# Buffer-reuse synchronisation in the attention output path and in the FFN output stores

A Trainium2 kernel in raw Bass, reviewed for correctness before it was run.

## The reference

~~~python
import numpy as np
import jax
import jax.numpy as jnp
def _softmax(x, axis=-1):
    return jax.nn.softmax(x, axis=axis)
def _gelu(x):
    return jax.nn.gelu(x, approximate=True)
def _silu(x):
    return jax.nn.silu(x)
def _sigmoid(x):
    return jax.nn.sigmoid(x)
def _layernorm(x, axis=-1, eps=1e-05):
    m = jnp.mean(x, axis=axis, keepdims=True)
    v = jnp.var(x, axis=axis, keepdims=True)
    return (x - m) / jnp.sqrt(v + eps)
def _scatter_add(tgt, idx, src, axis=0):
    return tgt.at[idx].add(src)
def _segment_sum(src, seg, n):
    return jax.ops.segment_sum(src, seg, n)
kernel_name = 'mk_decoder_preln_d1_seqx_r8_ffeecb'
def setup_inputs(seed: int=0):
    np.random.seed(seed)
    _w = jnp.asarray
    def _rec_inputs():
        import jax
        import jax.numpy as jnp
        _rk = jax.random.key(seed)
        x = -0.0002928 + 1 * jax.random.normal(jax.random.fold_in(_rk, 1), (8, 256, 128), jnp.float32)
        _lenS = 256 - jax.random.randint(jax.random.fold_in(_rk, 7), (8,), 0, max(1, 256 // 4) + 1, jnp.int32)
        _lenS2 = 256 - jax.random.randint(jax.random.fold_in(_rk, 8), (8,), 0, max(1, 256 // 4) + 1, jnp.int32)
        _ctx_1024P = jax.random.normal(jax.random.fold_in(_rk, 11), (8, 16, 128), jnp.float32)
        _ctx_1024c = jax.random.dirichlet(jax.random.fold_in(_rk, 511), 0.3 * jnp.ones((16,), jnp.float32), (8, 256))
        _ctx_1024t = jnp.einsum('bsk,bkd->bsd', _ctx_1024c, _ctx_1024P)
        _ctx_1024t = _ctx_1024t * jax.lax.rsqrt(jnp.mean(jnp.square(_ctx_1024t)) + 1e-12) * 0.953939
        ctx_1024 = -1.39393e-06 + 0.999914 * (_ctx_1024t + 0.3 * jax.random.normal(jax.random.fold_in(_rk, 611), (8, 256, 128), jnp.float32))
        _validS = jnp.arange(256)[None, :] < _lenS[:, None]
        _validS2 = jnp.arange(256)[None, :] < _lenS2[:, None]
        _causal = jnp.tril(jnp.ones((256, 256), dtype=bool))
        mask_BxS2_bf1 = jnp.ones((8, 256), dtype=bool)
        return (x, ctx_1024, mask_BxS2_bf1)
    x, ctx_1024, mask_BxS2_bf1 = _rec_inputs()
    def _L0_attn_setup():
        import jax, jax.numpy as jnp
        import numpy as np
        B, S, D = (1, 512, 128)
        H, W = (16, 64)
        HD = D // H
        key = jax.random.key(seed)
        k1, k2, k3 = jax.random.split(key, 3)
        x = jax.random.normal(k1, (B, S, D), dtype=jnp.float32)
        w_qkv = jax.random.normal(k2, (D, 3 * D), dtype=jnp.float32) * 0.02
        w_out = jax.random.normal(k3, (D, D), dtype=jnp.float32) * 0.02
        return {'x': x, 'w_qkv': w_qkv, 'w_out': w_out}
    _L0_attn_all = _L0_attn_setup()
    _L0_attn_in = {k: v for k, v in _L0_attn_all.items() if k in ('w_qkv', 'w_out')}
    del _L0_attn_all
    def _L0_xattn_setup():
        import jax, jax.numpy as jnp
        import numpy as np
        N_HEADS = 16
        D_MODEL = 128
        HEAD_DIM = D_MODEL // N_HEADS
        MASK_FILL = -100000000.0
        def _split_heads(x):
            B, S, _ = x.shape
            return x.reshape(B, S, N_HEADS, HEAD_DIM).transpose(0, 2, 1, 3)
        key = jax.random.key(seed)
        ks = jax.random.split(key, 12)
        B, L, P = (2, 256, 256)
        s = 1.0 / np.sqrt(D_MODEL).astype(np.float32)
        inp = {'q': jax.random.normal(ks[0], (B, L, D_MODEL), dtype=jnp.float32), 'k': jax.random.normal(ks[1], (B, P, D_MODEL), dtype=jnp.float32), 'v': jax.random.normal(ks[2], (B, P, D_MODEL), dtype=jnp.float32), 'attention_mask': jnp.ones((B, P), dtype=bool), 'Wq': jax.random.normal(ks[3], (D_MODEL, D_MODEL), dtype=jnp.float32) * s, 'bq': jnp.zeros((D_MODEL,), dtype=jnp.float32), 'Wk': jax.random.normal(ks[4], (D_MODEL, D_MODEL), dtype=jnp.float32) * s, 'bk': jnp.zeros((D_MODEL,), dtype=jnp.float32), 'Wv': jax.random.normal(ks[5], (D_MODEL, D_MODEL), dtype=jnp.float32) * s, 'bv': jnp.zeros((D_MODEL,), dtype=jnp.float32), 'Wo': jax.random.normal(ks[6], (D_MODEL, D_MODEL), dtype=jnp.float32) * s, 'bo': jnp.zeros((D_MODEL,), dtype=jnp.float32)}
        return inp
    _L0_xattn_all = _L0_xattn_setup()
    _L0_xattn_in = {k: v for k, v in _L0_xattn_all.items() if k in ('Wq', 'bq', 'Wk', 'bk', 'Wv', 'bv', 'Wo', 'bo')}
    del _L0_xattn_all
    def _L0_ffn_setup():
        import jax, jax.numpy as jnp
        import numpy as np
        B, S, D_MODEL, D_HIDDEN = (4, 256, 128, 512)
        def act_quant(x):
            scale = 127.0 / jnp.clip(jnp.max(jnp.abs(x), axis=-1, keepdims=True), 1e-05)
            return jnp.clip(jnp.round(x * scale), -128, 127) / scale
        def weight_quant(w):
            scale = 1.0 / jnp.clip(jnp.mean(jnp.abs(w)), 1e-05)
            return jnp.clip(jnp.round(w * scale), -1, 1) / scale
        def bit_linear(x, w):
            xq = x + jax.lax.stop_gradient(act_quant(x) - x)
            wq = w + jax.lax.stop_gradient(weight_quant(w) - w)
            return jnp.einsum('bsd,hd->bsh', xq, wq)
        def depthwise_conv1d(x_bcl, w, b):
            y = jax.lax.conv_general_dilated(x_bcl, w, window_strides=(1,), padding=[(1, 1)], dimension_numbers=('NCH', 'OIH', 'NCH'), feature_group_count=x_bcl.shape[1])
            return y + b[None, :, None]
        key = jax.random.key(seed)
        ks = jax.random.split(key, 5)
        lim1 = 1.0 / np.sqrt(D_MODEL)
        lim2 = 1.0 / np.sqrt(D_HIDDEN)
        limc = 1.0 / np.sqrt(3.0)
        return {'x': jax.random.normal(ks[0], (B, S, D_MODEL), dtype=jnp.float32), 'w1': jax.random.uniform(ks[1], (D_HIDDEN, D_MODEL), jnp.float32, -lim1, lim1), 'conv_w': jax.random.uniform(ks[2], (D_HIDDEN, 1, 3), jnp.float32, -limc, limc), 'conv_b': jax.random.uniform(ks[3], (D_HIDDEN,), jnp.float32, -limc, limc), 'w2': jax.random.uniform(ks[4], (D_MODEL, D_HIDDEN), jnp.float32, -lim2, lim2)}
    _L0_ffn_all = _L0_ffn_setup()
    _L0_ffn_in = {k: v for k, v in _L0_ffn_all.items() if k in ('w1', 'conv_w', 'conv_b', 'w2')}
    del _L0_ffn_all
    return {'x': x, 'ctx_1024': ctx_1024, 'mask_BxS2_bf1': mask_BxS2_bf1, 'L0_attn_w_qkv': _L0_attn_in['w_qkv'], 'L0_attn_w_out': _L0_attn_in['w_out'], 'L0_xattn_Wq': _L0_xattn_in['Wq'], 'L0_xattn_bq': _L0_xattn_in['bq'], 'L0_xattn_Wk': _L0_xattn_in['Wk'], 'L0_xattn_bk': _L0_xattn_in['bk'], 'L0_xattn_Wv': _L0_xattn_in['Wv'], 'L0_xattn_bv': _L0_xattn_in['bv'], 'L0_xattn_Wo': _L0_xattn_in['Wo'], 'L0_xattn_bo': _L0_xattn_in['bo'], 'L0_ffn_w1': _L0_ffn_in['w1'], 'L0_ffn_conv_w': _L0_ffn_in['conv_w'], 'L0_ffn_conv_b': _L0_ffn_in['conv_b'], 'L0_ffn_w2': _L0_ffn_in['w2']}
def reference(x, ctx_1024, mask_BxS2_bf1, L0_attn_w_qkv, L0_attn_w_out, L0_xattn_Wq, L0_xattn_bq, L0_xattn_Wk, L0_xattn_bk, L0_xattn_Wv, L0_xattn_bv, L0_xattn_Wo, L0_xattn_bo, L0_ffn_w1, L0_ffn_conv_w, L0_ffn_conv_b, L0_ffn_w2):
    import jax
    import jax.numpy as jnp
    def _L0_attn_ref(x, w_qkv, w_out):
        import jax, jax.numpy as jnp
        import numpy as np
        B, S, D = (1, 512, 128)
        H, W = (16, 64)
        HD = D // H
        b, s, d = x.shape
        qkv = x @ w_qkv
        q, k, v = jnp.split(qkv, 3, axis=-1)
        to_heads = lambda t: t.reshape(b, s, H, HD).transpose(0, 2, 1, 3)
        q, k, v = map(to_heads, (q, k, v))
        C = s // W
        qc = q.reshape(b, H, C, W, HD)
        kc = k.reshape(b, H, C, W, HD)
        vc = v.reshape(b, H, C, W, HD)
        zero = jnp.zeros_like(kc[:, :, :1])
        k_prev = jnp.concatenate([zero, kc[:, :, :-1]], axis=2)
        v_prev = jnp.concatenate([jnp.zeros_like(vc[:, :, :1]), vc[:, :, :-1]], axis=2)
        kcat = jnp.concatenate([k_prev, kc], axis=3)
        vcat = jnp.concatenate([v_prev, vc], axis=3)
        scores = jnp.einsum('bhcqd,bhckd->bhcqk', qc, kcat) / HD ** 0.5
        wq = jnp.arange(W)
        jk = jnp.arange(2 * W)
        ci = jnp.arange(C)
        causal = wq[:, None] + W >= jk[None, :]
        valid = ci[:, None, None] * W + jk[None, None, :] - W >= 0
        mask = causal[None] & valid
        scores = jnp.where(mask[None, None], scores, -jnp.inf)
        attn = jax.nn.softmax(scores, axis=-1)
        out = jnp.einsum('bhcqk,bhckd->bhcqd', attn, vcat)
        out = out.reshape(b, H, s, HD).transpose(0, 2, 1, 3).reshape(b, s, d)
        return out @ w_out
    def _L0_xattn_ref(q, k, v, attention_mask, Wq, bq, Wk, bk, Wv, bv, Wo, bo):
        import jax, jax.numpy as jnp
        import numpy as np
        N_HEADS = 16
        D_MODEL = 128
        HEAD_DIM = D_MODEL // N_HEADS
        MASK_FILL = -100000000.0
        def _split_heads(x):
            B, S, _ = x.shape
            return x.reshape(B, S, N_HEADS, HEAD_DIM).transpose(0, 2, 1, 3)
        qm = _split_heads(q @ Wq.T + bq)
        km = _split_heads(k @ Wk.T + bk)
        vm = _split_heads(v @ Wv.T + bv)
        scores = jnp.einsum('bnlh,bnph->bnlp', qm, km) / np.sqrt(HEAD_DIM).astype(np.float32)
        mask = attention_mask[:, None, None, :]
        scores = jnp.where(mask, scores, MASK_FILL)
        attn = jax.nn.softmax(scores, axis=-1)
        out = jnp.einsum('bnlp,bnph->bnlh', attn, vm)
        B, _, L, _ = out.shape
        out = out.transpose(0, 2, 1, 3).reshape(B, L, D_MODEL)
        return out @ Wo.T + bo
    def _L0_ffn_ref(x, w1, conv_w, conv_b, w2):
        import jax, jax.numpy as jnp
        import numpy as np
        B, S, D_MODEL, D_HIDDEN = (4, 256, 128, 512)
        def act_quant(x):
            scale = 127.0 / jnp.clip(jnp.max(jnp.abs(x), axis=-1, keepdims=True), 1e-05)
            return jnp.clip(jnp.round(x * scale), -128, 127) / scale
        def weight_quant(w):
            scale = 1.0 / jnp.clip(jnp.mean(jnp.abs(w)), 1e-05)
            return jnp.clip(jnp.round(w * scale), -1, 1) / scale
        def bit_linear(x, w):
            xq = x + jax.lax.stop_gradient(act_quant(x) - x)
            wq = w + jax.lax.stop_gradient(weight_quant(w) - w)
            return jnp.einsum('bsd,hd->bsh', xq, wq)
        def depthwise_conv1d(x_bcl, w, b):
            y = jax.lax.conv_general_dilated(x_bcl, w, window_strides=(1,), padding=[(1, 1)], dimension_numbers=('NCH', 'OIH', 'NCH'), feature_group_count=x_bcl.shape[1])
            return y + b[None, :, None]
        h = bit_linear(x, w1)
        h = depthwise_conv1d(h.transpose(0, 2, 1), conv_w, conv_b)
        h = h.transpose(0, 2, 1)
        h = jax.nn.silu(h)
        return bit_linear(h, w2)
    x = x + _L0_attn_ref(_layernorm(x, axis=-1), L0_attn_w_qkv, L0_attn_w_out)
    x = x + _L0_xattn_ref(_layernorm(x, axis=-1), ctx_1024, ctx_1024, mask_BxS2_bf1, L0_xattn_Wq, L0_xattn_bq, L0_xattn_Wk, L0_xattn_bk, L0_xattn_Wv, L0_xattn_bv, L0_xattn_Wo, L0_xattn_bo)
    x = x + _L0_ffn_ref(_layernorm(x, axis=-1), L0_ffn_w1, L0_ffn_conv_w, L0_ffn_conv_b, L0_ffn_w2)
    return x
_drawn_inputs = setup_inputs
def setup_inputs(seed=0):
    import zlib
    import numpy as np
    out = dict(_drawn_inputs(seed))
    spreads = {'L0_xattn_bq': (0.0, 0.399),
     'L0_xattn_bk': (0.0, 0.8),
     'L0_xattn_bv': (0.0, 0.1),
     'L0_xattn_bo': (0.0, 0.1)}
    factors = {'L0_attn_w_qkv': 7.703, 'L0_attn_w_out': 7.564}
    for name, (base, spread) in spreads.items():
        noise = np.random.default_rng([zlib.crc32(name.encode()), seed]).standard_normal(out[name].shape)
        drawn = base * np.exp(spread * noise) if base else spread * noise
        out[name] = jnp.asarray(drawn.astype(out[name].dtype))
    for name, factor in factors.items():
        out[name] = (out[name] * factor).astype(out[name].dtype)
    return out
~~~

## The kernel before

This version passed the check below.

Parts that the change does not touch are left out, as marked.

~~~python
from contextlib import ExitStack
import concourse.bass as bass
from concourse import mybir
F32 = mybir.dt.float32
BF16 = mybir.dt.bfloat16
U32 = mybir.dt.uint32
ACT = mybir.ActivationFunctionType
ALU = mybir.AluOpType
AX = mybir.AxisListType
P = 128
B, S, D = 8, 256, 128
TPB = S // P
H, HD = 16, 8
W = 64
CH = S // W
FH = 512
NB = FH // P
PAIRS = H // 2
SLOT = 64
MROW = 48
SETS = H // 4
VW = 32
SCALE = float(HD) ** -0.5
MASKED = -1.0e30
EPS = 1e-5
ROUND = 1.5 * 2.0 ** 23
QMAX = 127.0
TINY = 1e-5
RING = (6, 7)
Q_HIGH, Q_MID, Q_LOW = (0, 2, 3), (1, 4, 2), 3
K_HIGH, K_MID, K_LOW = (1, 1, 3), (0, 5, 2), 4
def decoder_kernel(nc, x, ctx_in, w_qkv, w_out, wq, bq, wk, bk, wv, bv, wo, bo, w1, conv_w, conv_b, w2, mask_in, out):
    with ExitStack() as ctx:
        def sb(name, shape, dt=F32):
            return ctx.enter_context(nc.sbuf_tensor(name, shape, dt))
        def sem(name):
            return ctx.enter_context(nc.semaphore(name))
        X = sb("X", [P, (B + 1) * TPB, D])
        CTX = sb("CTX", [P, (B + 1) * TPB, D])
        ps = ctx.enter_context(nc.psum_tensor("ps", [P, 8, 512], F32))
# ... lines 41 to 66 left out
        QT = sb("QT", [P, 2, PAIRS, S], BF16)
        KT = sb("KT", [P, 2, PAIRS, W + S], BF16)
        V = sb("V", [P, 2, CH, H, VW])
# ... lines 70 to 97 left out
        with nc.Block() as block:
            @block.sync
            def _(sp):
                for i in range(2):
                    n = B * TPB // 2
                    sp.dma_start(X[:, n * i:n * (i + 1), :],
                                 x.rearrange("b (t p) d -> p (b t) d", p=P)[:, n * i:n * (i + 1), :]).then_inc(x_in[i], 16)
                sp.dma_start(wqkv_sb[:], w_qkv).then_inc(w_in, 16)
                sp.dma_start(wout_sb[:], w_out).then_inc(w_in, 16)
                for i, (m, v) in enumerate(((wq, bq), (wk, bk), (wv, bv), (wo, bo))):
                    sp.dma_start(wraw[:, i, :], m).then_inc(w_in, 16)
                    sp.dma_start(brow[:, i, :], v.rearrange("(a d) -> a d", a=1)).then_inc(w_in, 16)
                sp.dma_start(CTX[:, 0:B * TPB, :], ctx_in.rearrange("b (t p) d -> p (b t) d", p=P)).then_inc(c_in, 16)
                sp.dma_start(mask_i[:], mask_in.rearrange("b (t p) -> (b t) p", p=P)).then_inc(m_in, 16)
            @block.scalar
            def _(act):
# ... lines 114 to 204 left out
        def wait_apart(eng, *waits):
            waits = [(s_, v_ if isinstance(v_, int) else eng.to_reg(v_)) for s_, v_ in waits]
            eng.wait_ge(s_pc, 1)
            for s_, v_ in waits:
                eng.wait_ge(s_, v_)
        def attention(cross):
            NS = 8 if cross else CH
            NM = 16 if cross else 8
# ... lines 213 to 224 left out
            ot_ps, rden_done, o_norm = sem(n + "o_turned"), sem(n + "rden"), sem(n + "o_normed")
            oT_ps, oT_sb = sem(n + "oT_turned"), sem(n + "oT")
            y_ps, y_done = sem(n + "y"), sem(n + "residual")
            def ring(stage, dt=F32):
                return bank(RING[stage % 2], dt)
            def heads(ap):
                return ap.rearrange("p (g c) -> p g c", c=HD)
            def pe_program(pe):
                def x_turn(b, p, free):
                    pe.wait_ge(normed, b + 1)
                    for s_, v_ in free:
                        pe.wait_ge(s_, v_)
                    for t in range(TPB):
                        last = nc.tensor.transpose(ring(10)[:, t * P:(t + 1) * P], xn[:, p, t, :], identf[:])
# ... lines 239 to 242 left out
                def qk_project(b, p, free):
                    pe.wait_ge(xT_sb, b + 1)
                    for s_, v_ in free:
                        pe.wait_ge(s_, v_)
                    for i in range(2):
                        for t in range(TPB):
                            o = ring(11)[:, (i * TPB + t) * D:(i * TPB + t + 1) * D]
                            if cross:
                                src = (xnT[:, p, W + t * P:W + (t + 1) * P], cT[:, p, t * P:(t + 1) * P])[i]
                                nc.tensor.matmul(o, src, wT[:, i, :], start=True, stop=False)
                                last = nc.tensor.matmul(o, ones[0:1, :], brow[:, i, :], start=False, stop=True)
                            else:
                                last = nc.tensor.matmul(o, xnT[:, p, W + t * P:W + (t + 1) * P],
                                                        wqkv_sb[:, i * D:(i + 1) * D], start=True, stop=True)
                    last.then_inc(qk_ps, 1)
                def stack_turn(b, p, i, free):
                    for s_, v_ in free:
                        pe.wait_ge(s_, v_)
                    if i == 0:
                        pe.wait_ge(highs, 2 * b + 2)
# ... lines 263 to 271 left out
                def v_project(b, p, free):
                    for s_, v_ in free:
                        pe.wait_ge(s_, v_)
                    pe.wait_ge(xT_sb, b + 1)
                    if cross:
                        for t in range(TPB):
                            o = ring(4)[:, t * D:(t + 1) * D]
                            nc.tensor.matmul(o, cT[:, p, t * P:(t + 1) * P], wT[:, 2, :], start=True, stop=False)
                            last = nc.tensor.matmul(o, ones[0:1, :], brow[:, 2, :], start=False, stop=True)
                    else:
                        for c in range(CH):
# ... lines 283 to 285 left out
                def max_scores(b, p, i):
# ... lines 287 to 289 left out
                    mb = bank(4 + i % 2)
                    if not (isinstance(b, int) and b == 0 and i < 2):
                        pe.wait_ge(m_max, NM * b + i - 1)
                    if cross:
# ... lines 294 to 298 left out
                    else:
                        t, j, pr0 = i // 4, i // 2 % 2, 4 * (i % 2)
                        nc.tensor.matmul(mb, identb[:], mask_q[:, t:t + 1, :].to_broadcast([P, 4, P]),
                                         start=True, stop=False, skip_group_check=True)
                        for u in range(4):
                            pr = pr0 + u
                            for cc in range(2):
                                k0 = W * (2 * t + cc)
                                last = nc.tensor.matmul(
                                    mb[W * cc:W * cc + W, u * P:(u + 1) * P],
                                    QT[64 * j:64 * j + 32, p, pr, k0:k0 + W],
                                    KT[64 * j:64 * j + 32, p, pr, k0:k0 + P],
                                    start=False, stop=(u == 3), skip_group_check=True)
                    last.then_inc(m_ps, 1)
                def max_turn(b, p, free):
                    pe.wait_ge(m_max, NM * b + NM)
                    for s_, v_ in free:
                        pe.wait_ge(s_, v_)
                    for t in range(TPB):
                        last = nc.tensor.transpose(ring(13, BF16)[0:H, t * P:(t + 1) * P], negm[:, t, :], identb[:])
                    last.then_inc(mT_ps, 1)
                def scores(b, p, g):
                    if g == 0:
                        pe.wait_ge(m_row, 32 * b + 32)
                    if not (isinstance(b, int) and b == 0 and g < 2):
                        pe.wait_ge(s_exp, NS * b + g - 1)
                    for half_ in range(2):
# ... lines 326 to 332 left out
                        else:
                            nc.tensor.matmul(o, identb[:], mask_k[:, min(g, 1):min(g, 1) + 1, :].to_broadcast([P, 8, W]),
                                             start=True, stop=False, skip_group_check=True)
                            for u in range(8):
                                r = 64 * half_
                                last = nc.tensor.matmul(o[:, u * W:(u + 1) * W],
                                                        KT[r:r + 64, p, u, W * g:W * g + P],
                                                        QT[r:r + 64, p, u, W * g:W * g + W],
                                                        start=False, stop=(u == 7), skip_group_check=True)
                    last.then_inc(s_ps, 1)
                def pv(b, p, i, free):
                    if i % 2 == 0:
                        for s_, v_ in free:
                            pe.wait_ge(s_, v_)
                    o = ring(9 if i < 2 else 12)
                    if i == 0:
# ... lines 349 to 368 left out
                def o_turn(b, t, free):
                    pe.wait_ge(o_done, 2 * b + 2)
                    for s_, v_ in free:
                        pe.wait_ge(s_, v_)
                    for st in range(SETS):
                        if cross:
# ... lines 375 to 379 left out
                def oT_turn(b, free):
                    pe.wait_ge(o_norm, 2 * b + 2)
                    for s_, v_ in free:
                        pe.wait_ge(s_, v_)
                    for t in range(TPB):
                        last = nc.tensor.transpose(ring(7)[:, t * P:(t + 1) * P], o_tok[:, t, :], identf[:])
                    last.then_inc(oT_ps, 1)
                def project(b, free):
                    pe.wait_ge(oT_sb, b + 1)
                    for s_, v_ in free:
                        pe.wait_ge(s_, v_)
                    for t in range(TPB):
                        o = ring(8)[:, t * D:(t + 1) * D]
                        last = nc.tensor.matmul(o, oT[:, t * P:(t + 1) * P], wT[:, 3, :] if cross else wout_sb[:],
                                                start=True, stop=not cross)
                        if cross:
                            last = nc.tensor.matmul(o, ones[0:1, :], brow[:, 3, :], start=False, stop=True)
                    last.then_inc(y_ps, 1)
                def step(b, p, fin, nxt):
                    q = 1 - p
                    first = isinstance(b, int) and b == 0
                    if nxt:
                        stack_turn(b + 1, q, 0, [(xT_sb, b + 2)] + ([] if first else [(o_done, 2 * b)]))
# ... lines 403 to 454 left out
                qk_project(0, 0, [])
                for i in range(4):
                    stack_turn(0, 0, i, ([(xT_sb, 1)], [(rest_done, 1)], [(qT_sb, 1)], [(kT_sb, 1)])[i])
                v_project(0, 0, [(qT_sb, 2)])
                x_turn(1, 1, [(v_sb, 1)])
                qk_project(1, 1, [(kT_sb, 2)])
                for i in range(NM):
                    max_scores(0, 0, i)
                max_turn(0, 0, [(rest_done, 2)])
                step(0, 0, False, True)
                with pe.Fori(0, (B - 2) // 2) as k:
                    step(2 * k + 1, 1, True, True)
                    step(2 * k + 2, 0, True, True)
                step(B - 1, 1, True, False)
                o_turn(B - 1, 0, [])
                o_turn(B - 1, 1, [])
                oT_turn(B - 1, [])
                project(B - 1, [])
            def act_program(act):
                def x_copy(b, p):
                    act.wait_ge(xT_ps, b + 1)
                    if not (isinstance(b, int) and b < 2):
                        act.wait_ge(v_ps, b - 1)
                    if cross:
                        nc.scalar.copy(cT[:, p, :], ring(10)[:, S:2 * S])
                    nc.scalar.copy(xnT[:, p, W:W + S], ring(10)[:, 0:S]).then_inc(xT_sb, 1)
                def high_copy(b):
                    act.wait_ge(qk_ps, b + 1)
                    if not (isinstance(b, int) and b == 0):
                        act.wait_ge(highs, 2 * b)
                    nc.scalar.copy(high[:].rearrange("p a g c -> p (a g c)"), ring(11)).then_inc(high_done, 1)
                def q_copy(b, p, t):
                    act.wait_ge(st_ps, 4 * b + 2 * t + 1)
                    if t == 0 and not (isinstance(b, int) and b < 2):
                        act.wait_ge(s_ps, NS * (b - 1))
                    nc.scalar.copy(QT[:, p, :, t * P:(t + 1) * P],
                                   ring(2 * t, BF16).rearrange("p (r s) -> p r s", s=P)).then_inc(qT_sb, 1)
                def v_copy(b, p):
                    act.wait_ge(v_ps, b + 1)
                    if not (isinstance(b, int) and b < 2):
                        act.wait_ge(pv_ps, 4 * (b - 1))
                    nw = TPB if cross else CH
                    nc.scalar.copy(V[:, p, 0:nw, :, 0:HD], ring(4)[:, 0:nw * D].rearrange("p (w h c) -> p w h c", w=nw, c=HD)).then_inc(v_sb, 1)
                def exp(b, g):
                    act.wait_ge(s_ps, NS * b + g + 1)
                    if not (isinstance(b, int) and b == 0):
                        act.wait_ge(pv_ps, 4 * (b - 1) + (g // 2 if cross else g) + 1)
                    k = 2 * (g % 2)
                    nc.scalar.activation(probs[:, g, :], ps[:, k:k + 2, :].rearrange("p a n -> p (a n)"), ACT.Exp,
                                         scale=SCALE).then_inc(s_exp, 1)
                def o_copy(b, i):
                    act.wait_ge(pv_ps, 4 * b + 2 * i + 2)
                    if not (isinstance(b, int) and b == 0):
                        act.wait_ge(ot_ps, 2 * b)
                    nc.scalar.copy(o_sb[:, i, :], ring(9 if i == 0 else 12)).then_inc(o_done, 1)
                def m_copy(b):
                    act.wait_ge(mT_ps, b + 1)
                    if not (isinstance(b, int) and b == 0):
                        act.wait_ge(m_row, 32 * b)
                    nc.scalar.copy(mT[:], ring(13, BF16)[0:H, 0:S]).then_inc(mT_sb, 1)
                def oT_copy(b):
                    act.wait_ge(oT_ps, b + 1)
                    if not (isinstance(b, int) and b == 0):
                        act.wait_ge(y_ps, b)
                    nc.scalar.copy(oT[:], ring(7)[:, 0:S]).then_inc(oT_sb, 1)
                def step(b, p, fin, nxt):
                    q = 1 - p
                    if nxt:
                        q_copy(b + 1, q, 0)
                        q_copy(b + 1, q, 1)
                    exp(b, 0)
                    if nxt:
                        v_copy(b + 1, q)
                    exp(b, 1)
                    if cross:
                        exp(b, 2)
                    if fin:
                        oT_copy(b - 1)
                    if cross:
                        exp(b, 3)
                    exp(b, 4 if cross else 2)
                    o_copy(b, 0)
                    exp(b, 5 if cross else 3)
                    if nxt:
                        x_copy(b + 2, p)
                    if cross:
                        exp(b, 6)
                    if nxt:
                        high_copy(b + 2)
                    if cross:
                        exp(b, 7)
                    o_copy(b, 1)
                    if nxt:
                        m_copy(b + 1)
                x_copy(0, 0)
                high_copy(0)
                q_copy(0, 0, 0)
                q_copy(0, 0, 1)
                v_copy(0, 0)
                x_copy(1, 1)
                high_copy(1)
                m_copy(0)
                step(0, 0, False, True)
                with act.Fori(0, (B - 2) // 2) as k:
                    step(2 * k + 1, 1, True, True)
                    step(2 * k + 2, 0, True, True)
                step(B - 1, 1, True, False)
                oT_copy(B - 1)
            def vec_program(v):
                def x_stats(b, p):
                    if not (isinstance(b, int) and b < 2):
                        v.wait_ge(normed, b - 1)
                    for t in range(TPB):
                        nc.vector.bn_stats(bnst[:, p, t, :], tile_at(X, b, t)).then_inc(stats1, 1)
                    for t in range(TPB):
                        wait_apart(v, (stats1, 2 * b + t + 1))
                        nc.vector.bn_aggr(mv[:, p, t, :], bnst[:, p, t, :]).then_inc(stats, 1)
                def rest_make(b):
                    v.wait_ge(high_done, b + 1)
                    if not (isinstance(b, int) and b == 0):
                        v.wait_ge(low_done, 2 * b)
                    nc.vector.tensor_tensor(rest[:].rearrange("p a g c -> p (a g c)"), ring(11),
                                            high[:].rearrange("p a g c -> p (a g c)"), ALU.subtract).then_inc(rest_done, 1)
                def high_stack(b):
                    if not (isinstance(b, int) and b == 0):
                        v.wait_ge(st_ps, 4 * b)
                    for i, (stack, (first, by, count)) in enumerate(((q_stack, Q_HIGH), (k_stack, K_HIGH))):
                        dst = slots(stack, first, by, count)
                        nc.vector.tensor_copy(dst, repeated(high[:, i], count)).then_inc(highs, 1)
                def k_copy(b, p, t):
                    v.wait_ge(st_ps, 4 * b + 2 * t + 2)
                    if t == 0 and not (isinstance(b, int) and b < 2):
                        v.wait_ge(s_ps, NS * (b - 1))
                    nc.vector.tensor_copy(KT[:, p, :, W + t * P:W + (t + 1) * P],
                                          ring(2 * t + 1, BF16).rearrange("p (r s) -> p r s", s=P)).then_inc(kT_sb, 1)
                def max_take(b, i):
                    v.wait_ge(m_ps, NM * b + i + 1)
                    if i == 0 and not (isinstance(b, int) and b == 0):
                        v.wait_ge(mT_ps, b)
                    if cross:
                        t, j, pr0 = i % 2, i // 2 % 2, 2 * (i // 4)
                        o = negm[:, t, j * PAIRS + pr0:j * PAIRS + pr0 + 2]
                        src = bank(4 + i % 2).rearrange("p (r s) -> p r s", r=2)
                    else:
                        t, j, pr0 = i // 4, i // 2 % 2, 4 * (i % 2)
                        o = negm[:, t, j * PAIRS + pr0:j * PAIRS + pr0 + 4]
                        src = bank(4 + i % 2).rearrange("p (r s) -> p r s", r=4)
                    nc.vector.tensor_reduce(o, src, AX.X, ALU.max, negate=True).then_inc(m_max, 1)
                def norm(b, t):
                    v.wait_ge(ot_ps, 2 * b + t + 1)
                    src = ring(5 + t).rearrange("p (h c) -> p h c", c=VW)
                    if t == 0 and not (isinstance(b, int) and b == 0):
                        v.wait_ge(oT_ps, b)
                    nc.vector.reciprocal(rden[:, t, :], src[:, :, HD]).then_inc(rden_done, 1)
                    v.wait_ge(rden_done, 2 * b + t + 1)
                    nc.vector.tensor_tensor(heads(o_tok[:, t, :]), src[:, :, 0:HD],
                                            rden[:, t, :].unsqueeze(2).to_broadcast([P, H, HD]), ALU.mult).then_inc(o_norm, 1)
                def residual(b):
                    v.wait_ge(y_ps, b + 1)
                    dst = X[:, bass.ds(TPB * b, TPB), :]
                    nc.vector.tensor_tensor(dst, ring(8)[:, 0:TPB * D].rearrange("p (t d) -> p t d", t=TPB), dst,
                                            ALU.add).then_inc(y_done, 1)
                def step(b, p, fin, nxt):
                    q = 1 - p
                    if nxt:
                        x_stats(b + 2, p)
                        k_copy(b + 1, q, 0)
                        k_copy(b + 1, q, 1)
                    if fin:
                        norm(b - 1, 0)
                        norm(b - 1, 1)
                    per = NM // 8
                    if nxt:
                        for i in range(4 * per):
                            max_take(b + 1, i)
                    if fin:
                        residual(b - 1)
                    if nxt:
                        for i in range(4 * per, NM):
                            max_take(b + 1, i)
                        rest_make(b + 2)
                        high_stack(b + 2)
                x_stats(0, 0)
                rest_make(0)
                high_stack(0)
                x_stats(1, 1)
                k_copy(0, 0, 0)
                k_copy(0, 0, 1)
                rest_make(1)
                high_stack(1)
                for i in range(NM):
                    max_take(0, i)
                step(0, 0, False, True)
                with v.Fori(0, (B - 2) // 2) as k:
                    step(2 * k + 1, 1, True, True)
                    step(2 * k + 2, 0, True, True)
                step(B - 1, 1, True, False)
                norm(B - 1, 0)
                norm(B - 1, 1)
                residual(B - 1)
            def slots(stack, first, by, count):
                last = first + by * (count - 1)
                return stack[:, :, :].rearrange("p g (s c) -> p g s c", c=HD)[:, :, first:last + 1:by, :]
            def repeated(part, count):
                return part.unsqueeze(2).to_broadcast([P, TPB * H, count, HD])
            def pool_program(g):
                def normalise(b, p):
                    g.wait_ge(stats, 2 * b + 2)
                    if not (isinstance(b, int) and b < 2):
                        g.wait_ge(xT_ps, b - 1)
                    nc.gpsimd.tensor_tensor(ve[:, p, :], mv[:, p, :, 1], eps[:], ALU.add).then_inc(pool_ln, 1)
                    g.wait_ge(pool_ln, 3 * b + 1)
                    nc.gpsimd.tensor_tensor(rstd[:, p, :], ve[:, p, :], half[:], ALU.pow).then_inc(pool_ln, 1)
                    if cross:
                        nc.gpsimd.tensor_copy(cst[:, p], CTX[:, bass.ds(TPB * b, TPB), :])
# ... lines 670 to 674 left out
                def split(b):
                    wait_apart(g, (rest_done, b + 1), *([] if isinstance(b, int) and b == 0 else [(st_ps, 4 * b)]))
                    if cross:
                        nc.gpsimd.tensor_tensor(k_stack[:, :, MROW + 1].rearrange("p (t h) -> p t h", t=TPB),
# ... lines 679 to 692 left out
            def g_steps(g, normalise, split):
# ... lines 694 to 696 left out
                with g.Fori(0, (B - 2) // 2) as k:
# ... lines 698 to 700 left out
                    split(2 * k + 4)
            def sync_program(sp):
                def rows(b, p):
                    sp.wait_ge(mT_sb, b + 1)
                    for j in range(2):
                        sp.dma_start(QT[64 * j + MROW:64 * j + MROW + 1, p, :, :],
                                     mT[j * PAIRS:(j + 1) * PAIRS, :]).then_inc(m_row, 16)
                rows(0, 0)
                rows(1, 1)
                with sp.Fori(0, (B - 2) // 2) as k:
                    rows(2 * k + 2, 0)
                    rows(2 * k + 3, 1)
            with nc.Block() as block:
# ... lines 714 to 731 left out
                @block.sync
                def _(sp):
                    sync_program(sp)
        attention(False)
        attention(True)
        xs = sb("xs", [P, 2, TPB, D])
# ... lines 738 to 754 left out
        down_ps, o_ready, padded = sem("f_down"), sem("f_out_ready"), sem("f_padded")
        o_sent = [sem(f"f_out_sent{i}") for i in range(2)]
        def early(b, n):
            return isinstance(b, int) and b < n
        with nc.Block() as block:
            @block.tensor
            def _(pe):
# ... lines 762 to 794 left out
                def down(b, p):
# ... lines 796 to 802 left out
                    last.then_inc(down_ps, 1)
                def step(b, p, nxt):
                    abs_turn(b, p)
                    if nxt:
# ... lines 807 to 815 left out
                x_turn(1, 1)
                step(0, 0, True)
                with pe.Fori(0, (B - 2) // 2) as k:
                    step(2 * k + 1, 1, True)
                    step(2 * k + 2, 0, True)
                step(B - 1, 1, False)
            @block.scalar
            def _(act):
# ... lines 824 to 830 left out
                def silu(b, p):
                    for n in range(NB):
                        act.wait_ge(up_ps, 2 * b + n // 2 + 1)
                        if n == 0 and not early(b, 2):
                            act.wait_ge(hv_done, b - 1)
                        nc.scalar.activation(hid[:, p, n, :], bank(2 * p + n // 2)[:, (n % 2) * S:(n % 2 + 1) * S],
# ... lines 837 to 848 left out
            def _(v):
# ... lines 850 to 862 left out
                    nc.vector.tensor_scalar(rs[:, p, :], mx[:, p, 1, :], 1.0 / QMAX, unit, ALU.mult, ALU.mult)
                    v.wait_ge(steps, 3 * b + 3)
                    nc.vector.tensor_scalar(mx[:, p, 3, :], mx[:, p, 2, :], QMAX, None, ALU.mult).then_inc(done, 1)
                def x_scales(b, p):
                    v.wait_ge(normed, b + 1)
                    if not early(b, 2):
                        v.wait_ge(x_quant, b - 1)
                    nc.vector.tensor_reduce(xm[:, p, 0, :], xn[:, p], AX.X, ALU.max,
                                            apply_absolute_value=True).then_inc(x_steps, 1)
                    scales(xm, xrs, b, p, x_steps, x_scaled, 1.0)
                def abs_max(b, p):
                    v.wait_ge(act_done, NB * b + NB)
                    nc.vector.tensor_scalar(habs[:].bitcast(U32), hid[:, p].bitcast(U32), 0x7FFFFFFF, None,
                                            ALU.bitwise_and).then_inc(ab_steps, 1)
                    v.wait_ge(ab_steps, 3 * b + 1)
                    nc.vector.tensor_tensor(ab[:, p], habs[:, 0:2, :], habs[:, 2:4, :], ALU.max).then_inc(ab_steps, 1)
                    v.wait_ge(ab_steps, 3 * b + 2)
                    if not early(b, 2):
                        v.wait_ge(ab_ps, b - 1)
                    nc.vector.tensor_tensor(ab2[:, p], ab[:, p, 0, :], ab[:, p, 1, :], ALU.max).then_inc(ab_steps, 1)
                def h_scales(b, p):
                    v.wait_ge(ab_ps, b + 1)
                    if not early(b, 2):
                        v.wait_ge(sp_ps, b - 1)
                    nc.vector.tensor_reduce(hm[:, p, 0, :], bank(5)[:, 0:S].rearrange("p (t s) -> p t s", t=TPB), AX.X,
                                            ALU.max, apply_absolute_value=True).then_inc(h_steps, 1)
                    scales(hm, hrs, b, p, h_steps, h_scaled, wsc[:, 1:2])
                def quantise(b, p):
                    v.wait_ge(sp_ps, b + 1)
                    if not early(b, 1):
                        v.wait_ge(hq_done, b)
                    nc.vector.tensor_tensor(hv[:], hid[:, p], bank(6)[:, 0:S].unsqueeze(1).to_broadcast([P, NB, S]),
                                            ALU.mult).then_inc(hv_done, 1)
                    v.wait_ge(hv_done, b + 1)
                    if not early(b, 2):
                        v.wait_ge(down_ps, b - 1)
                    nc.vector.tensor_scalar(hq[:, p], hv[:], ROUND, ROUND, ALU.add, ALU.subtract).then_inc(hq_done, 1)
                def finish(b, p, sent):
                    v.wait_ge(down_ps, b + 1)
                    if not early(b, 2):
                        v.wait_ge(o_sent[p], 16 * sent)
                    for t in range(TPB):
                        nc.vector.scalar_tensor_tensor(out=ob[:, p, t, :], in0=bank(7)[:, t * D:(t + 1) * D],
                                                       scalar=hrs[:, p, t:t + 1], in1=tile_at(X, b, t),
                                                       op0=ALU.mult, op1=ALU.add).then_inc(o_ready, 1)
                def step(b, p, nxt, sent):
                    abs_max(b, p)
                    if nxt:
                        x_stats(b + 2, p)
                    h_scales(b, p)
                    if nxt:
                        x_scales(b + 2, p)
                    quantise(b, p)
                    finish(b, p, sent)
                nc.vector.memset(xqT[:, :, 0:1], 0.0)
                nc.vector.memset(xqT[:, :, S + 1:S + 2], 0.0).then_inc(padded, 1)
                x_stats(0, 0)
                x_scales(0, 0)
                x_stats(1, 1)
                x_scales(1, 1)
                step(0, 0, True, 0)
                with v.Fori(0, (B - 2) // 2) as k:
                    step(2 * k + 1, 1, True, k)
                    step(2 * k + 2, 0, True, k + 1)
                step(B - 1, 1, False, B // 2 - 1)
            @block.gpsimd
            def _(g):
                def normalise(b, p):
                    g.wait_ge(stats, 2 * b + 2)
                    if not early(b, 2):
                        g.wait_ge(x_scaled, b - 1)
                    nc.gpsimd.tensor_tensor(ve[:, p, :], mv[:, p, :, 1], eps[:], ALU.add).then_inc(pool_ln, 1)
                    g.wait_ge(pool_ln, 3 * b + 1)
                    nc.gpsimd.tensor_tensor(rstd[:, p, :], ve[:, p, :], half[:], ALU.pow).then_inc(pool_ln, 1)
                    nc.gpsimd.tensor_tensor(xc[:, p], X[:, bass.ds(TPB * b, TPB), :],
                                            mv[:, p, :, 0:1].to_broadcast([P, TPB, D]), ALU.subtract).then_inc(pool_ln, 1)
                    g.wait_ge(pool_ln, 3 * b + 3)
                    nc.gpsimd.tensor_tensor(xn[:, p], xc[:, p], rstd[:, p, :].unsqueeze(2).to_broadcast([P, TPB, D]),
                                            ALU.mult).then_inc(normed, 1)
                    wait_apart(g, (x_scaled, b + 1), (normed, b + 1), *([] if early(b, 2) else [(xT_ps, b - 1)]))
                    for t in range(TPB):
                        nc.gpsimd.tensor_scalar(xs[:, p, t, :], xn[:, p, t, :], xm[:, p, 3, t:t + 1], ROUND,
                                                ALU.mult, ALU.add).then_inc(xq_steps, 1)
                    for t in range(TPB):
                        wait_apart(g, (xq_steps, 2 * b + t + 1))
                        last = nc.gpsimd.tensor_scalar(xs[:, p, t, :], xs[:, p, t, :], ROUND, xrs[:, p, t:t + 1],
                                                       ALU.subtract, ALU.mult)
                    last.then_inc(x_quant, 1)
                normalise(0, 0)
                normalise(1, 1)
                normalise(2, 0)
                with g.Fori(0, (B - 2) // 2) as k:
                    normalise(2 * k + 3, 1)
                    normalise(2 * k + 4, 0)
            @block.sync
            def _(sp):
                def send(b, p):
                    sp.wait_ge(o_ready, TPB * b + TPB)
                    sp.dma_start(out.rearrange("b (t p) d -> p (b t) d", p=P)[:, bass.ds(TPB * b, TPB), :],
                                 ob[:, p]).then_inc(o_sent[p], 16)
                with sp.Fori(0, B // 2) as k:
                    send(2 * k, 0)
                    send(2 * k + 1, 1)
                for s_ in o_sent:
                    sp.wait_ge(s_, 16 * B // 2)
_INS = ['x', 'ctx_1024', 'L0_attn_w_qkv', 'L0_attn_w_out', 'L0_xattn_Wq', 'L0_xattn_bq', 'L0_xattn_Wk', 'L0_xattn_bk',
        'L0_xattn_Wv', 'L0_xattn_bv', 'L0_xattn_Wo', 'L0_xattn_bo', 'L0_ffn_w1', 'L0_ffn_conv_w', 'L0_ffn_conv_b',
        'L0_ffn_w2', 'mask_BxS2_bf1']
def kernel(**inputs):
    import numpy as _np
    import concourse.bacc as _bacc
    from concourse import mybir as _mybir
    from concourse.bass_utils import run_bass_kernel_spmd as _run
    nc = _bacc.Bacc("TRN2", target_bir_lowering=False, num_devices=1)
    arrays, args = {}, []
    for name in _INS:
        a = _np.ascontiguousarray(inputs[name])
        if a.dtype == _np.bool_:
            a = a.view(_np.uint8)
        arrays[f"in_{name}_dram"] = a
        args.append(nc.dram_tensor(f"in_{name}_dram", a.shape, _mybir.dt.from_np(a.dtype), kind="ExternalInput").ap())
    args.append(nc.dram_tensor("out_dram", (B, S, D), F32, kind="ExternalOutput").ap())
    decoder_kernel(nc, *args)
    return _run(nc, [arrays], core_ids=[0]).results[0]["out_dram"]
~~~

## The change

The change trims the synchronisation around two single-buffered tiles in both attention passes, `oT` and `o_tok`. Each reuse then rests on the wait that already delivers the new data from TensorE. In the FFN it gives the odd output buffer an initial credit on `o_sent[1]`, so both calls of the Vector loop body wait for `16 * (k + 1)`. The tail call and the final wait for `o_sent[1]` on the sync queue are moved by the same credit.

~~~diff
--- before.py
+++ after.py
@@ -513,10 +513,8 @@
                         act.wait_ge(m_row, 32 * b)
                     nc.scalar.copy(mT[:], ring(13, BF16)[0:H, 0:S]).then_inc(mT_sb, 1)
                 def oT_copy(b):
                     act.wait_ge(oT_ps, b + 1)
-                    if not (isinstance(b, int) and b == 0):
-                        act.wait_ge(y_ps, b)
                     nc.scalar.copy(oT[:], ring(7)[:, 0:S]).then_inc(oT_sb, 1)
                 def step(b, p, fin, nxt):
                     q = 1 - p
                     if nxt:
@@ -602,10 +600,8 @@
                     nc.vector.tensor_reduce(o, src, AX.X, ALU.max, negate=True).then_inc(m_max, 1)
                 def norm(b, t):
                     v.wait_ge(ot_ps, 2 * b + t + 1)
                     src = ring(5 + t).rearrange("p (h c) -> p h c", c=VW)
-                    if t == 0 and not (isinstance(b, int) and b == 0):
-                        v.wait_ge(oT_ps, b)
                     nc.vector.reciprocal(rden[:, t, :], src[:, :, HD]).then_inc(rden_done, 1)
                     v.wait_ge(rden_done, 2 * b + t + 1)
                     nc.vector.tensor_tensor(heads(o_tok[:, t, :]), src[:, :, 0:HD],
                                             rden[:, t, :].unsqueeze(2).to_broadcast([P, H, HD]), ALU.mult).then_inc(o_norm, 1)
@@ -921,11 +917,11 @@
                 x_stats(1, 1)
                 x_scales(1, 1)
                 step(0, 0, True, 0)
                 with v.Fori(0, (B - 2) // 2) as k:
-                    step(2 * k + 1, 1, True, k)
+                    step(2 * k + 1, 1, True, k + 1)
                     step(2 * k + 2, 0, True, k + 1)
-                step(B - 1, 1, False, B // 2 - 1)
+                step(B - 1, 1, False, B // 2)
             @block.gpsimd
             def _(g):
                 def normalise(b, p):
                     g.wait_ge(stats, 2 * b + 2)
@@ -959,13 +955,14 @@
                 def send(b, p):
                     sp.wait_ge(o_ready, TPB * b + TPB)
                     sp.dma_start(out.rearrange("b (t p) d -> p (b t) d", p=P)[:, bass.ds(TPB * b, TPB), :],
                                  ob[:, p]).then_inc(o_sent[p], 16)
+                sp.sem_inc(o_sent[1], 16)
                 with sp.Fori(0, B // 2) as k:
                     send(2 * k, 0)
                     send(2 * k + 1, 1)
-                for s_ in o_sent:
-                    sp.wait_ge(s_, 16 * B // 2)
+                sp.wait_ge(o_sent[0], 16 * B // 2)
+                sp.wait_ge(o_sent[1], 16 * (B // 2 + 1))
 _INS = ['x', 'ctx_1024', 'L0_attn_w_qkv', 'L0_attn_w_out', 'L0_xattn_Wq', 'L0_xattn_bq', 'L0_xattn_Wk', 'L0_xattn_bk',
         'L0_xattn_Wv', 'L0_xattn_bv', 'L0_xattn_Wo', 'L0_xattn_bo', 'L0_ffn_w1', 'L0_ffn_conv_w', 'L0_ffn_conv_b',
         'L0_ffn_w2', 'mask_BxS2_bf1']
 def kernel(**inputs):
~~~

## The check

The check is the build for the chip, then a run in the instruction-level simulator with its race detector on. The run must end, and the outputs must be finite and agree with the reference within bounds. The ways it can end:

A. it passes
B. a data race: two accesses to the same memory (SBUF, PSUM or DRAM) that nothing orders, a PSUM bank conflict among them
C. a semaphore race: a wait that different increments can meet, or an increment or clear that is not ordered with a wait and can change what the wait sees
D. deadlock or hang: instructions wait on each other for ever, whether the build finds the cycle, the simulator stops, or the run times out
E. NaN or inf turns up in an output or on the way
F. wrong values: finite, but they differ from the reference by more than the check allows
G. a read of memory that was never written or still holds another tile's data, or an access out of bounds
H. the build refuses the kernel: no space, an operand or instruction that the hardware rules do not allow, or a check of the builder such as low-precision accumulation
I. the chip stops the program with an error

## The review, before the run

**`oT` (written by ACT in `oT_copy`, read by PE in `project`).** The dropped wait was `act.wait_ge(y_ps, b)`, meaning that `project(b-1)` had finished reading `oT`. What remains is `act.wait_ge(oT_ps, b + 1)`, raised by the last transpose of `oT_turn(b)`.

The question is whether PE issues `project(b-1)` before `oT_turn(b)`. Part of the PE `step` is left out, but the other engines fix its order.
- Vector runs `residual(b-1)`, which waits for `y_ps >= b`, inside its own step b, before the second half of `max_take(b + 1, i)`.
- PE's `max_scores` for that block waits on `m_max`, so `project(b-1)` must be in PE step b.
- `oT_turn(b)` needs `o_norm >= 2*b + 2`, which comes from `norm(b, ·)` in Vector step b+1 or in the tail.

So `project(b-1)` comes first. The Trainium skill's TensorE page says matmuls start and complete in program order. The kernel already leans on that wherever only `last.then_inc(...)` signals a group. `oT_ps >= b+1` therefore implies `y_ps >= b`. For b = 7, `oT_turn(7)` follows `step(B - 1, 1, True, False)`, which contains `project(6)`.

**`o_tok` (written by Vector in `norm`, read by PE in `oT_turn`).** The dropped wait was `oT_ps >= b`. The remaining `v.wait_ge(ot_ps, 2 * b + t + 1)` is raised by `o_turn(b, t)`. That turn waits for `o_done >= 2*b + 2`, which ACT reaches only at the end of its step b, so it sits in PE step b+1 or the tail. `oT_turn(b-1)` is in PE step b. At t = 0, `ot_ps >= 2b+1` already covers the reads of `oT_turn(b-1)`.

**`rden`.** The next reciprocal overwrites `rden[:, t, :]`. PE waited for `o_norm >= 2b` before `oT_turn(b-1)`, so `ot_ps >= 2b+1` still carries the completion of the earlier multiply. The same-engine read after write keeps `v.wait_ge(rden_done, 2 * b + t + 1)`.

**PSUM banks 6 and 7.** PE's own `free` waits and `oT_sb` serialise ring reuse, and none changed. The remaining waits carry a later point of the PE stream than the dropped ones, so no transitive ordering is lost.

**`o_sent[1]`, trip by trip.** `sp.sem_inc(o_sent[1], 16)` runs before the store loop.
- b=1 (k=0) waits for 16. Only the credit can meet it, because `send(1)` needs `o_ready >= 4`, which comes from `finish(1)` after this wait.
- b=3 (k=1) waits for 32: the credit plus all 16 of `send(1)`.
- b=5 (k=2) waits for 48: the credit plus sends 1 and 3.
- b=7 waits for `16 * (B // 2)` = 64: the credit plus sends 1, 3 and 5.
- The final wait is `16 * (B // 2 + 1)` = 80: the credit plus four sends.

At each `finish`, the previous store from `ob[:, 1]` is fully done. Send b+2 is issued only after `finish(b+2)`, which itself waited for send b. Two stores therefore never share the semaphore in flight, and partial DMA counts cannot stand in for one another. The credit precedes every DMA increment, both by SP program order and through `o_ready`.

**`o_sent[0]`.** It gets no credit and its waits stay at 16, 32 and 48 for b = 2, 4, 6. The final value is 16*8//2 = 64, from four sends. This is right.

**Hang.** The credit waits on nothing, so b=1 cannot stall. Every other target equals an attainable total.

**Values, shapes, uninitialised reads.** No operand, dtype or index changes. All sixteen output tiles are still stored and waited for.

**Least trusted place.** `sp.sem_inc(o_sent[1], 16)` puts an engine increment on a DMA semaphore. The Trainium skill's DMA page advises a dedicated semaphore that is 0 at first DMA use, and here it is 16. Nothing shown says that the build or the simulator enforces this. The increments only add, and 16 keeps every target a multiple of 16. A refusal by the builder, or an objection from the detector to mixed increments, is the remaining risk.

Chances: A 87%, B 3%, C 4%, D 1%, E 0.5%, F 0.5%, G 0.5%, H 3%, I 0.5%.

Forecast: A

## The result

The version passed the check.

## Which parts matter

Each of these was run through the same check:

- the change without its part at lines 517 to 518 (from `if not (isinstance(b, int) and b == 0):`) of the kernel before: passed the check
- the change without its part at lines 606 to 607 (from `if t == 0 and not (isinstance(b, int) and b == 0):`) of the kernel before: passed the check
- the change without its part at lines 966 to 967 (from `for s_ in o_sent:`) of the kernel before: failed with a semaphore race ("SemaphoreRace: The program ends on core 0 but no engine of the core is ordered after these semaphore increments. Wait for each on core 0 before the program ends (a plain Pool drain also waits for Pool's own DMAs): /   semaphore $202 f_out_sent1: SP (I-5034) (incremented it to 80)")

## Why

**`oT`, without `act.wait_ge(y_ps, b)`.** The new write in `oT_copy(b)` must follow the reads in `project(b-1)`. Printed lines order the two through Vector.
- `residual(b-1)`, called in Vector's step b, holds Vector at `v.wait_ge(y_ps, b + 1)` with b replaced by b-1, so `y_ps >= b`.
- `norm(b, ·)` comes later in Vector's program, in step b+1 or in the tail, and raises `o_norm`.
- `oT_turn(b)` starts with `pe.wait_ge(o_norm, 2 * b + 2)` and raises `oT_ps`.
- `oT_copy(b)` still has `act.wait_ge(oT_ps, b + 1)`.

For b = 7 the order is `residual(6)` in `step(B - 1, 1, True, False)`, then the tail's `norm(B - 1, ·)`. The dropped wait was already implied.

**`o_tok`, without `v.wait_ge(oT_ps, b)`.** `norm(b, 0)` must follow the reads in `oT_turn(b-1)`. Here one printed chain runs through ACT.
- In ACT's step b, `oT_copy(b - 1)` waits for `oT_ps >= b`, and `o_copy(b, 1)` comes after it.
- `o_copy(b, 1)` raises `o_done` to 2b+2, and `o_turn` starts with `pe.wait_ge(o_done, 2 * b + 2)`.
- `norm` keeps `v.wait_ge(ot_ps, 2 * b + t + 1)`.

If ACT called `oT_copy(b - 1)` after `o_copy(b, 1)`, this chain would be gone (not run). A second chain, through Vector, does not use that order: `residual(b - 1)`, earlier in Vector's program than `norm(b, 0)`, waits for `y_ps >= b`; `project(b - 1)` raises that after waiting for `oT_sb >= b`; and `oT_copy(b - 1)` raises `oT_sb` after waiting for `oT_ps >= b`.

Putting either removed wait back by itself also passed. That shows each wait was harmless to keep. It does not show which chain the race detector used.

**`ob[:, 1]` and the credit.** `sp.sem_inc(o_sent[1], 16)` moves the whole count up by one store. In `finish`, b = 1, 3, 5 and 7 wait for 16, 32, 48 and 64. Those are the credit alone, then the credit plus one, two and three finished stores. Each wait before reuse therefore still covers the store issued two batches earlier.

Only the credit can meet the first target. `send(1)` waits for `o_ready >= 4`, and `finish(1)` raises that after its own wait. Each later store on this semaphore is likewise issued only after Vector has waited for the one before it, so two stores never add to it at once.

After the credit and four stores the semaphore stands at 80. The run that kept the old final loop settles this number. There both semaphores were awaited to 64 only, and the tool reported `f_out_sent1` "incremented it to 80" with no engine ordered after it. The last odd store would have been left unawaited. `sp.wait_ge(o_sent[1], 16 * (B // 2 + 1))` is the line that answers it. `o_sent[0]` has no credit and rightly ends at 64.

**Slips that were not run.**
- With the credit but the old arguments `k` and `B // 2 - 1`, b = 3, 5 and 7 would wait for 16, 32 and 48. Each is one store short, so Vector could overwrite `ob[:, 1]` while the previous store still reads it.
- With the new arguments but no credit, Vector would wait in `finish(1)` for 16. SP's `send(1)` comes after that in the data flow and needs `o_ready >= 4`, so neither could move.

**What the evidence leaves open.** The credit, the loop argument and the tail argument were not left out one at a time. No run measures time, so whether the change gains anything is unknown.

## On a chip

The Trainium skill's page "DMA: Bandwidth & Descriptors" says that a DMA semaphore must be 0 at first DMA use, and `o_sent[1]` stands at 16 when `send(1)` is issued. The simulator accepted that, and no run on a chip is shown. The credit departs from the page's rule, so this pass does not clear it for a chip.

## The review in hindsight

The forecast was right. The deciding step was the trip-by-trip count of `o_sent[1]`, ending in "the credit plus four sends". The run with the old final waits confirmed it, naming 80 as the value reached. The review also tested whether any store could meet the first wait and closed that with `o_ready >= 4`.

One gap is real though harmless. For the two dropped waits the review placed PE calls by inference. "`oT_turn(b-1)` is in PE step b" is stated with no line behind it, and the `oT` argument then leans on TensorE's program order.

Printed lines give both orders without that. Vector calls `residual(b - 1)` in step b, before `norm(b, ·)` in the next step. ACT calls `oT_copy(b - 1)` before `o_copy(b, 1)`. Following those two programs would have closed both points without placing any PE call by inference.

The 3% each for a builder refusal and a data race, and the 4% for a semaphore race over the credit, were modest and did not mislead.

## What to carry to other kernels

When a wait is removed as redundant, look for the chain that replaces it through the waits in every engine's program, including engines that touch neither end of the buffer. When a semaphore is given a starting credit, move every wait on it by the same amount, in the loop, in the tail and at the end of the program; if it is a DMA semaphore, first settle the rule above that it must be 0 at first DMA use. The run that left only the final wait behind failed, because the last increment was awaited by no engine. A part whose absence also passes shows only that this check does not require it; it does not show which ordering carries the load.
